# A change to a kernel

A Trainium2 kernel in Tile for eight cores. Each change is traced through the code before it is run; then its result is given, and at the end why.

## The inputs

From the reference program:

~~~python
kernel_name = 'mk_adaln_d1_jaxref_r8_b87bcb'
_drawn_inputs = setup_float32
def setup_float32(seed: int=0):
    np.random.seed(seed)
    _w = jnp.asarray
    def _L0_attn_setup():
        import jax, jax.numpy as jnp
        import numpy as np
        NHEAD = 8
        ATTN_EPS = 1e-06
        LN_EPS = 1e-05
        def _layernorm(y, g, b):
            mu = jnp.mean(y, axis=-1, keepdims=True)
            var = jnp.var(y, axis=-1, keepdims=True)
            return (y - mu) * jax.lax.rsqrt(var + LN_EPS) * g + b
        key = jax.random.key(0)
        ks = jax.random.split(key, 6)
        B, L, D = (2, 1024, 128)
        s = 1.0 / np.sqrt(D)
        return {'x': jax.random.normal(ks[0], (B, L, D), jnp.float32), 'Wq': jax.random.normal(ks[1], (D, D), jnp.float32) * s, 'Wm': jax.random.normal(ks[2], (D, D), jnp.float32) * s, 'W1': jax.random.normal(ks[3], (D, 2 * D), jnp.float32) * s, 'W2': jax.random.normal(ks[4], (2 * D, D), jnp.float32) * (1.0 / np.sqrt(2 * D)), 'g1': jnp.ones((D,), jnp.float32), 'b1': jnp.zeros((D,), jnp.float32), 'g2': jnp.ones((D,), jnp.float32), 'b2': jnp.zeros((D,), jnp.float32)}
    _L0_attn_in = _L0_attn_setup()
    def _L0_ffn_setup():
        import jax, jax.numpy as jnp
        import numpy as np
        key = jax.random.key(0)
        k0, k1, k2, k3 = jax.random.split(key, 4)
        B, S, D, F, E = (8, 256, 128, 256, 8)
        x = jax.random.normal(k0, (B, S, D), dtype=jnp.float32)
        Wg = jax.random.normal(k1, (D, E), dtype=jnp.float32) * 0.02
        W1 = jax.random.normal(k2, (E, D, F), dtype=jnp.float32) * 0.02
        W2 = jax.random.normal(k3, (E, F, D), dtype=jnp.float32) * 0.02
        return {'x': x, 'Wg': Wg, 'W1': W1, 'W2': W2}
    _L0_ffn_in = _L0_ffn_setup()
    _L0_c = _w((lambda *s: np.random.randn(*s).astype(np.float32) * 0.05)(2, 128))
    _L0_wmod = _w((lambda *s: np.random.randn(*s).astype(np.float32) * 0.05)(128, 6 * 128) * 128 ** (-0.5))
    _d = {'L0_attn_x': _L0_attn_in['x'], 'L0_attn_Wq': _L0_attn_in['Wq'], 'L0_attn_Wm': _L0_attn_in['Wm'], 'L0_attn_W1': _L0_attn_in['W1'], 'L0_attn_W2': _L0_attn_in['W2'], 'L0_attn_g1': _L0_attn_in['g1'], 'L0_attn_b1': _L0_attn_in['b1'], 'L0_attn_g2': _L0_attn_in['g2'], 'L0_attn_b2': _L0_attn_in['b2'], 'L0_ffn_Wg': _L0_ffn_in['Wg'], 'L0_ffn_W1': _L0_ffn_in['W1'], 'L0_ffn_W2': _L0_ffn_in['W2'], 'L0_c': _L0_c, 'L0_wmod': _L0_wmod}
    _x0 = _d['L0_attn_x']
    _d['L0_attn_x'] = jax.random.normal(jax.random.fold_in(jax.random.key(0), 1), (2, 2048, 128), dtype=_x0.dtype)
    del _x0
    return _d
def setup_float32(seed=0):
    import zlib
    import numpy as np
    out = dict(_drawn_inputs(seed))
    spreads = {'L0_attn_g1': (1.0, 0.2),
     'L0_attn_b1': (0.0, 0.334),
     'L0_attn_g2': (1.0, 0.2),
     'L0_attn_b2': (0.0, 0.332)}
    factors = {'L0_ffn_Wg': 8.0, 'L0_ffn_W1': 8.0, 'L0_ffn_W2': 8.0}
    for name, (base, spread) in spreads.items():
        noise = np.random.default_rng([zlib.crc32(name.encode()), seed]).standard_normal(out[name].shape)
        drawn = base * np.exp(spread * noise) if base else spread * noise
        out[name] = jnp.asarray(drawn.astype(out[name].dtype))
    for name, factor in factors.items():
        out[name] = (out[name] * factor).astype(out[name].dtype)
    return out
def setup_inputs():
    return {k: jnp.asarray(v).astype(jnp.bfloat16) for k, v in setup_float32(0).items()}
~~~

## The kernel

This version passes the check below.

~~~python
from concourse import mybir
import concourse.bass as bass
F32 = mybir.dt.float32
BF16 = mybir.dt.bfloat16
F16 = mybir.dt.float16
I32 = mybir.dt.int32
I16 = mybir.dt.int16
ALU = mybir.AluOpType
ACT = mybir.ActivationFunctionType
AX = mybir.AxisListType
ENG = mybir.EngineType
GROUPS = [list(range(8))]
SC = 2.0 ** -11
def input_shard_spec():
    return {"L0_attn_x": (None, ("core_a", "core_b", "hbm"), None)}
def kernel(tc, ins, outs):
    nc = tc.nc
    ins = {k: v[tuple(slice(None) for _ in v.shape)] for k, v in ins.items()}
    out = outs[0][:, :, :]
    with (
        tc.sbuf_pool(name="cst", bufs=1) as cst,
        tc.sbuf_pool(name="wrk", bufs=1) as wrk,
        nc.allow_low_precision(reason="16-bit operands of matmuls"),
        tc.manual_schedule(engines={ENG.PE, ENG.DVE, ENG.Activation, ENG.Pool, ENG.SP}),
    ):
        body(tc, nc, ins, out, cst, wrk)
def body(tc, nc, ins, out, cst, wrk):
    V, A, G, PE, SP = nc.vector, nc.scalar, nc.gpsimd, nc.tensor, nc.sync
    def sb(shape, dt, name):
        return wrk.tile(shape, dt, name=name, tag=name)
    def ct(shape, dt, name):
        return cst.tile(shape, dt, name=name, tag=name)
    pools = [tc.psum_pool(name="pa", bufs=1)]
    pp = [pools[0].__enter__()]
    def ps(tag, shape, dt, name):
        return pp[0].tile(shape, dt, name=name, tag=tag)
    def mm(o, l, r, start=True, stop=True, **kw):
        return PE.matmul(o, l, r, start=start, stop=stop, skip_group_check=True, **kw)
    kv_all = sb([128, 8, 66], F16, "kv_all")
    key_all = sb([128, 8, 4], F32, "key_all")
    thr_all = sb([128, 8, 1], F32, "thr_all")
    o_all = [sb([128, 8, 256], BF16, "o_all%d" % b) for b in range(2)]
    x = sb([128, 2, 2, 128], BF16, "x")
    SP.dma_start(out=x[:], in_=ins["L0_attn_x"].rearrange("b (p t) d -> p b t d", t=2))
    cT = sb([128, 2], BF16, "cT")
    A.dma_start(out=cT[:], in_=ins["L0_c"].rearrange("b d -> d b"))
    A.preload_act_table_set("natural_log_exp_and_others")
    wmod = sb([128, 768], BF16, "wmod")
    SP.dma_start(out=wmod[:], in_=ins["L0_wmod"])
    wq = sb([128, 128], BF16, "wq")
    SP.dma_start(out=wq[:], in_=ins["L0_attn_Wq"])
    wmw2 = sb([128, 3, 128], BF16, "wmw2")
    SP.dma_start(out=wmw2[:, 0, :], in_=ins["L0_attn_Wm"])
    SP.dma_start(out=wmw2[:, 1:3, :], in_=ins["L0_attn_W2"].rearrange("(p k) d -> p k d", k=2))
    w1 = sb([128, 256], BF16, "w1")
    SP.dma_start(out=w1[:], in_=ins["L0_attn_W1"])
    gbc = sb([128, 4], BF16, "gbc")
    for i, n in enumerate(["g1", "g2", "b1", "b2"]):
        SP.dma_start(out=gbc[:, i:i + 1], in_=ins["L0_attn_" + n].rearrange("(d o) -> d o", o=1))
    wg = sb([128, 8], BF16, "wg")
    SP.dma_start(out=wg[:], in_=ins["L0_ffn_Wg"])
    wf1 = sb([128, 8, 256], BF16, "wf1")
    SP.dma_start(out=wf1[:], in_=ins["L0_ffn_W1"].rearrange("e d f -> d e f"))
    wf2 = sb([128, 8, 2, 128], BF16, "wf2")
    SP.dma_start(out=wf2[:], in_=ins["L0_ffn_W2"].rearrange("e (p k) d -> p e k d", k=2))
    ones = ct([128, 512], F16, "ones")
    V.memset(ones[:, 0:128], 1.0)
    V.memset(ones[:, 128:512], 1.0)
    epsL = ct([128, 1], F32, "epsL")
    V.memset(epsL[:], 1e-6 * SC)
    onesD = ct([128, 1], F16, "onesD")
    V.memset(onesD[:], 1.0 / 128)
    vt = sb([128, 4, 4, 33], F16, "vt")
    V.memset(vt[:, :, :, 32:33], 1.0)
    c1024 = ct([32, 128], BF16, "c1024")
    V.memset(c1024[:], 1024.0)
    c64 = ct([32, 128], BF16, "c64")
    V.memset(c64[:], 64.0)
    oneb = ct([32, 128], BF16, "oneb")
    V.memset(oneb[:], 1.0)
    eps = ct([128, 1], F32, "eps")
    V.memset(eps[:], 1e-5)
    neg1 = ct([128, 1], F32, "neg1")
    V.memset(neg1[:], -1.0)
    ident = ct([128, 128], F16, "ident")
    G.affine_select(ident[:], ones[:, 0:128], [[-1, 128]], ALU.is_equal, 0.0, base=0, channel_multiplier=1)
    identb = ct([128, 128], BF16, "identb")
    G.tensor_copy(identb[:], ident[:])
    cmat = ct([128, 128], F16, "cmat")
    G.tensor_scalar(cmat[:], ident[:], -1.0 / 128, 1.0, ALU.add, ALU.mult)
    identE = ct([128, 128, 8], F16, "identE")
    G.tensor_copy(identE[:], ident[:].unsqueeze(2).to_broadcast([128, 128, 8]))
    maskh = ct([128, 8], F16, "maskh")
    mtmp = ct([128, 8], F16, "mtmp")
    G.affine_select(mtmp[:], ones[:, 0:8], [[-16, 8]], ALU.is_ge, 0.0, base=0, channel_multiplier=1)
    G.affine_select(maskh[:], mtmp[:], [[16, 8]], ALU.is_ge, 0.0, base=15, channel_multiplier=-1)
    mask = ct([128, 8, 16], F16, "mask")
    maskf = mask[:].rearrange("p h v -> p (h v)")
    G.tensor_copy(mask[:], maskh[:].unsqueeze(2).to_broadcast([128, 8, 16]))
    iot = ct([128, 32, 4], BF16, "iot")
    G.iota(iot[:], [[1, 32], [0, 4]], base=0, channel_multiplier=0, allow_small_or_imprecise_dtypes=True)
    L2 = ct([128, 2, 32], F16, "L2")
    l2t = ct([128, 2, 32], F16, "l2t")
    for i in range(2):
        G.affine_select(l2t[:, i, :], ones[:, 0:32], [[-4, 32]], ALU.is_ge, 0.0, base=-4 * i, channel_multiplier=1)
        G.affine_select(L2[:, i, :], l2t[:, i, :], [[4, 32]], ALU.is_ge, 0.0, base=3 + 4 * i, channel_multiplier=-1)
    L1 = ct([128, 32], F16, "L1")
    G.tensor_sub(L1[:], L2[:, 0, :], L2[:, 1, :])
    Lsh = L2[:, 1, :]
    bm = ct([128, 4], F16, "bm")
    V.reduce_max(bm[:], ident[:].rearrange("p (a j) -> p j a", j=4), axis=AX.X)
    tieC = ct([128, 8, 4], F32, "tieC")
    for e in range(8):
        G.memset(tieC[:, e, :], 1.0 - e * 2.0 ** -20)
    wscr, wtag = [None], ["B7"]
    def warm(n):
        for _ in range(n):
            if wscr[0] is None:
                wscr[0] = ps(wtag[0], [128, 512], F32, "wscr")
            mm(wscr[0][:], ones[:, 0:128], ones[:])
    warm(6)
    st = sb([128, 4, 6], F32, "st")
    mv = sb([128, 4, 2], F32, "mv")
    ec = sb([128, 2], F32, "ec")
    rc = sb([128, 2], F32, "rc")
    sil = sb([128, 2], BF16, "sil")
    lnv = sb([128, 4], F32, "lnv")
    rstd1 = sb([128, 4], F32, "rstd1")
    xt = x[:].rearrange("p b t d -> p (b t) d")
    A.activation(ec[:], cT[:], ACT.Exp, scale=-1.0)
    V.bn_stats(st[:, 0, :], xt[:, 0, :])
    V.bn_stats(st[:, 1, :], xt[:, 1, :])
    V.tensor_scalar_add(ec[:], ec[:], 1.0)
    V.bn_stats(st[:, 2, :], xt[:, 2, :])
    V.reciprocal(rc[:], ec[:])
    V.bn_stats(st[:, 3, :], xt[:, 3, :])
    V.tensor_mul(sil[:], cT[:], rc[:])
    for t in range(4):
        V.bn_aggr(mv[:, t, :], st[:, t, :])
    A.activation(lnv[:], mv[:, :, 1], ACT.Ln, bias=eps[:])
    A.activation(rstd1[:], lnv[:], ACT.Exp, scale=-0.5)
    modp = ps("B0", [128, 6, 2], F32, "modp")
    for j in range(6):
        mm(modp[:, j, :], wmod[:, j * 128:(j + 1) * 128], sil[:])
    qt = [ps("B%d" % (1 + b), [128, 256], F32, "qt%d" % b) for b in range(2)]
    qf = [ps("B%d" % (3 + b), [128, 256], F32, "qf%d" % b) for b in range(2)]
    for i in range(2):
        mm(qt[i][:], ones[0:1, 0:128], ones[0:1, 0:256], stop=False)
        mm(qf[i][:], ones[0:1, 0:128], ones[0:1, 0:256], stop=False)
    mod = sb([128, 6, 2], F32, "mod")
    cab = sb([128, 2, 2], F32, "cab")
    V.tensor_copy(mod[:], modp[:])
    V.tensor_scalar_add(cab[:], modp[:, 1:5:3, :], 1.0)
    nmr = sb([128, 4], F32, "nmr")
    V.scalar_tensor_tensor(nmr[:], mv[:, :, 0], -1.0, rstd1[:], ALU.mult, ALU.mult)
    xn = sb([128, 4, 128], F16, "xn")
    xtp = [ps("B%d" % (5 + b), [128, 256], F16, "xtp%d" % b) for b in range(2)]
    V.tensor_scalar(xn[:, 0, :], xt[:, 0, :], mv[:, 0, 0:1], rstd1[:, 0:1], ALU.subtract, ALU.mult)
    A.activation(xn[:, 2, :], xt[:, 2, :], ACT.Identity, bias=nmr[:, 2:3], scale=rstd1[:, 2:3])
    G.tensor_scalar(xn[:, 3, :], xt[:, 3, :], rstd1[:, 3:4], nmr[:, 3:4], ALU.mult, ALU.add)
    V.tensor_scalar(xn[:, 1, :], xt[:, 1, :], mv[:, 1, 0:1], rstd1[:, 1:2], ALU.subtract, ALU.mult)
    warm(1)
    for t in range(4):
        PE.transpose(xtp[t // 2][:, (t % 2) * 128:(t % 2 + 1) * 128], xn[:, t, :], ident[:])
    hT = sb([128, 512], F16, "hT")
    h0, h1 = slice(0, 256), slice(256, 512)
    hb = [h0, h1]
    V.tensor_scalar(hT[:, h0], xtp[0][:], cab[:, 0, 0:1], mod[:, 0, 0:1], ALU.mult, ALU.add)
    A.activation(hT[:, h1], xtp[1][:], ACT.Identity, bias=mod[:, 0, 1:2], scale=cab[:, 0, 1:2])
    gg = mod[:, 2:6:3, :]
    sg = sb([128, 2, 2], F32, "sg")
    G.tensor_scalar(sg[:], gg, 0.0, 2.0, ALU.is_ge, ALU.mult)
    G.tensor_scalar(sg[:], sg[:], -1.0, 1.0, ALU.add, ALU.mult)
    gs = sb([128, 2, 2], F32, "gs")
    G.tensor_mul(gs[:], gg, sg[:])
    G.tensor_scalar(gs[:], gs[:], 0.25, 1.0, ALU.max, ALU.mult)
    G.tensor_mul(gs[:], gs[:], sg[:])
    bsum = sb([128, 1], F32, "bsum")
    G.tensor_add(bsum[:], gbc[:, 2:3], gbc[:, 3:4])
    gcol = sb([128, 5, 2], F16, "gcol")
    for i in range(2):
        G.tensor_mul(gcol[:, i, :], gs[:, 0, :], gbc[:, i:i + 1].to_broadcast([128, 2]))
    G.tensor_mul(gcol[:, 2, :], gs[:, 0, :], bsum[:].to_broadcast([128, 2]))
    for t in range(4):
        mm(qt[t // 2][:, (t % 2) * 128:(t % 2 + 1) * 128], hT[:, t * 128:(t + 1) * 128], wq[:], start=False)
    for b in range(2):
        mm(qf[b][:], wq[:], hT[:, hb[b]], start=False)
    wTp = ps("B5", [128, 3, 128], BF16, "wTp")
    for i in range(3):
        PE.transpose(wTp[:, i, :], wmw2[:, i, :], identb[:])
    et = sb([128, 2, 512], F16, "et")
    kt = sb([128, 2, 512], F16, "kt")
    def vin(b):
        return vt[:, 2 * b:2 * b + 2, :, 0:32], qt[b][:].rearrange("p (t j v) -> p t j v", t=2, j=4)
    def feat(i, b):
        V.scalar_tensor_tensor(kt[:, i, hb[b]], et[:, i, hb[b]], 1.0, (qf if i else qt)[b][:], ALU.min, ALU.max)
    A.activation(et[:, 0, h0], qt[0][:], ACT.Exp, bias=neg1[:])
    o, i = vin(1)
    V.tensor_scalar_add(o, i, -1.0)
    A.activation(et[:, 0, h1], qt[1][:], ACT.Exp, bias=neg1[:])
    feat(0, 0)
    o, i = vin(0)
    A.activation(o, i, ACT.Identity, bias=neg1[:])
    feat(0, 1)
    kvp = ps("B0", [128, 2, 33], F32, "kvp")
    for b in (1, 0):
        for j in range(4):
            for t2 in range(2):
                t = b * 2 + t2
                mm(kvp[32 * j:32 * j + 32, b, :], kt[:, 0, t * 128 + 32 * j:t * 128 + 32 * j + 32], vt[:, t, j, :], start=(t2 == 0), stop=(t2 == 1), tile_position=(0, 32 * j))
    kv_mine = sb([128, 66], F16, "kv_mine")
    V.tensor_scalar_mul(kv_mine[:], kvp[:].rearrange("p b c -> p (b c)"), SC)
    with tc.collective(replica_groups=GROUPS, shared_outs=[kv_all[:], key_all[:], thr_all[:], o_all[0][:], o_all[1][:]], sems=5) as cc:
        cc.remote_dma_broadcast_einops(kv_all[:], kv_mine[:], remote_sem=cc.sems[0], repeat="R p f -> S p R f")
        cc.wait_inc(cc.sems[0], 16, acquire=[kv_all[:]])
        G.tensor_copy(gcol[:, 3, :], gs[:, 1, :])
        G.tensor_copy(gcol[:, 4, :], mod[:, 3, :])
        wgs = sb([128, 2, 8], F16, "wgs")
        G.tensor_mul(wgs[:], wg[:].unsqueeze(1).to_broadcast([128, 2, 8]), cab[:, 1, :].unsqueeze(2).to_broadcast([128, 2, 8]))
        wT = sb([128, 3, 128], BF16, "wT")
        A.copy(wT[:], wTp[:])
        A.activation(et[:, 1, h0], qf[0][:], ACT.Exp, bias=neg1[:])
        A.activation(et[:, 1, h1], qf[1][:], ACT.Exp, bias=neg1[:])
        dga = sb([128, 2, 128], F16, "dga")
        V.tensor_scalar(dga[:, 0, :], ident[:], gs[:, 0, 0:1], None, ALU.mult)
        feat(1, 0)
        V.tensor_scalar(dga[:, 1, :], ident[:], gs[:, 0, 1:2], None, ALU.mult)
        feat(1, 1)
        QF = kt[:, 1, :]
        rgb = sb([128, 2], F32, "rgb")
        V.reciprocal(rgb[:], gs[:, 1, :])
        rgb16 = sb([128, 2], F16, "rgb16")
        V.tensor_copy(rgb16[:], rgb[:])
        gbw = ps("B1", [128, 512], F32, "gbw")
        for i in range(2):
            for b in range(2):
                mm(gbw[:, (2 * i + b) * 128:(2 * i + b + 1) * 128], gcol[:, i, b:b + 1].to_broadcast([128, 128]), ident[:])
        wp1 = ps("B6", [128, 384], F32, "wp1")
        mm(wp1[:, 0:256], wT[:, 0, :], w1[:])
        mm(wp1[:, 256:384], wT[:, 0, :], cmat[:])
        wm1c = sb([128, 384], F16, "wm1c")
        A.copy(wm1c[:], wp1[:])
        wp2 = ps("B5", [128, 2, 128], F32, "wp2")
        for k in range(2):
            mm(wp2[:, k, :], wT[:, 1 + k, :], cmat[:])
        w2c = sb([128, 2, 128], F16, "w2c")
        A.copy(w2c[:], wp2[:])
        wmc = wm1c[:, 256:384]
        kvs = ps("B0", [128, 2, 33], F32, "kvs")
        for r in range(8):
            mm(kvs[:].rearrange("p b c -> p (b c)"), ident[:], kv_all[:, r, :], start=(r == 0), stop=(r == 7))
        wkv = sb([128, 2, 2, 128], F16, "wkv")
        mask4 = mask[:].rearrange("p (j h) v -> p j (h v)", j=4)
        den = [ps("B%d" % (3 + b), [128, 256], F32, "den%d" % b) for b in range(2)]
        msp = ps("B5", [128, 512], F32, "msp")
        for b in range(2):
            V.tensor_scalar(wkv[:, b, 0, :], maskf, kvs[:, b, 32:33], None, ALU.mult)
            mm(den[b][:], wkv[:, b, 0, :], QF[:, hb[b]])
        for b in range(2):
            V.tensor_mul(wkv[:, b, 1, :].rearrange("p (j c) -> p j c", j=4), kvs[:, b, 0:32].unsqueeze(1).to_broadcast([128, 4, 32]), mask4)
            mm(msp[:, hb[b]], wkv[:, b, 1, :], QF[:, hb[b]])
        gbb = ps("B2", [128, 512], F32, "gbb")
        for t in range(4):
            o = gbb[:, t * 128:(t + 1) * 128]
            mm(o, identb[:], xt[:, t, :], stop=False)
            mm(o, gcol[:, 2, t // 2:t // 2 + 1].to_broadcast([128, 128]), ident[:], start=False, stop=False)
            mm(o, hT[:, t * 128:(t + 1) * 128], dga[:, t // 2, :], start=False)
        lden = sb([128, 512], F32, "lden")
        zf = sb([128, 512], F16, "zf")
        base = sb([128, 4, 128], F32, "base")
        for b in range(2):
            A.activation(lden[:, hb[b]], den[b][:], ACT.Ln, bias=epsL[:])
            A.activation(zf[:, hb[b]], lden[:, hb[b]], ACT.Exp, scale=-1.0)
        A.copy(base[:], gbb[:].rearrange("p (t d) -> p t d", t=4))
        wmg = sb([128, 2, 128], F16, "wmg")
        w2g = sb([128, 2, 2, 128], F16, "w2g")
        V.tensor_mul(wmg[:], wmc.unsqueeze(1).to_broadcast([128, 2, 128]), gbw[:, 0:256].rearrange("p (b d) -> p b d", b=2))
        def mkw2g(k):
            V.tensor_mul(w2g[:, k, :, :], w2c[:, k, :].unsqueeze(1).to_broadcast([128, 2, 128]), gbw[:, 256:512].rearrange("p (b d) -> p b d", b=2))
        mkw2g(0)
        msgn = sb([128, 512], F16, "msgn")
        hid = sb([128, 2, 512], F16, "hid")
        hidp = [ps("B%d" % (6 - 3 * b), [128, 2, 256], F32, "hidp%d" % b) for b in range(2)]
        fc0 = ps("B4", [128, 512], F32, "fc0")
        ym = ps("B1", [128, 4, 128], F32, "ym")
        sq = sb([128, 2, 512], F16, "sq")
        rcon = ps("B0", [128, 4, 8], F32, "rcon")
        for b in range(2):
            mm(rcon[:, b, :], gcol[:, 4, b:b + 1].to_broadcast([128, 128]), wg[:])
        mm(rcon[:, 2:4, :].rearrange("p b e -> p (b e)"), cmat[:], wgs[:].rearrange("p b e -> p (b e)"))
        wgc = sb([128, 2, 8], F16, "wgc")
        lcon = sb([128, 2, 8], F32, "lcon")
        warm(2)
        for b in range(2):
            V.tensor_mul(msgn[:, hb[b]], msp[:, hb[b]], zf[:, hb[b]])
            for k in range(2):
                mm(hidp[b][:, k, :], wm1c[:, k:256:2], msgn[:, hb[b]])
            mm(fc0[:, hb[b]], wmc, msgn[:, hb[b]])
        A.activation(hid[:, :, h0], hidp[0][:], ACT.Relu)
        V.tensor_relu(hid[:, :, h1], hidp[1][:])
        mkw2g(1)
        A.activation(sq[:, 0, :], fc0[:], ACT.Square)
        for t in range(4):
            mm(ym[:, t, :], msgn[:, t * 128:(t + 1) * 128], wmg[:, t // 2, :])
        fc1 = ps("B5", [128, 512], F32, "fc1")
        mlp = ps("B2", [128, 4, 128], F32, "mlp")
        rr = sb([128, 2, 4], F32, "rr")
        lr = sb([128, 2, 4], F32, "lr")
        def var(i):
            vp = ps("B0", [128, 4], F32, "vp%d" % i)
            for t in range(4):
                mm(vp[:, t:t + 1], sq[:, i, t * 128:(t + 1) * 128], onesD[:])
            A.activation(lr[:, i, :], vp[:], ACT.Ln, bias=eps[:])
            A.activation(rr[:, i, :], lr[:, i, :], ACT.Exp, scale=-0.5)
        V.tensor_copy(wgc[:], rcon[:, 2:4, :])
        V.tensor_copy(lcon[:], rcon[:, 0:2, :])
        for b in range(2):
            for k in range(2):
                mm(fc1[:, hb[b]], w2c[:, k, :], hid[:, k, hb[b]], start=(k == 0), stop=(k == 1))
        var(0)
        A.activation(sq[:, 1, :], fc1[:], ACT.Square)
        for t in range(4):
            for k in range(2):
                mm(mlp[:, t, :], hid[:, k, t * 128:(t + 1) * 128], w2g[:, k, t // 2, :], start=(k == 0), stop=(k == 1))
        var(1)
        gbq = ps("B4", [128, 2, 2, 128], F32, "gbq")
        for b in range(2):
            mm(gbq[:, 0, b, :], gcol[:, 3, b:b + 1].to_broadcast([128, 128]), ident[:])
            mm(gbq[:, 1, b, :], rgb16[:, b:b + 1].to_broadcast([128, 128]), ident[:])
        gbr = sb([128, 2, 2, 128], F32, "gbr")
        A.copy(gbr[:], gbq[:])
        x1a = sb([128, 4, 128], F32, "x1a")
        x1 = sb([128, 4, 128], F16, "x1")
        st2 = sb([128, 4, 6], F32, "st2")
        mv2 = sb([128, 4, 2], F32, "mv2")
        x1Tp = [ps("B%d" % (6 - 3 * b), [128, 256], F16, "x1Tp%d" % b) for b in range(2)]
        x1T = sb([128, 512], F16, "x1T")
        for t in range(4):
            V.scalar_tensor_tensor(x1a[:, t, :], ym[:, t, :], rr[:, 0, t:t + 1], base[:, t, :], ALU.mult, ALU.add)
        for t in range(4):
            V.scalar_tensor_tensor(x1[:, t, :], mlp[:, t, :], rr[:, 1, t:t + 1], x1a[:, t, :], ALU.mult, ALU.add)
            PE.transpose(x1Tp[t // 2][:, (t % 2) * 128:(t % 2 + 1) * 128], x1[:, t, :], ident[:])
            if t:
                V.bn_stats(st2[:, t - 1, :], x1[:, t - 1, :])
            if t % 2 == 1:
                A.copy(x1T[:, hb[t // 2]], x1Tp[t // 2][:])
        V.bn_stats(st2[:, 3, :], x1[:, 3, :])
        for t in range(4):
            V.bn_aggr(mv2[:, t, :], st2[:, t, :])
        lgp = ps("B0", [128, 4, 8], F32, "lgp")
        for t in range(4):
            mm(lgp[:, t, :], x1T[:, t * 128:(t + 1) * 128], wgc[:, t // 2, :])
        lnv2 = sb([128, 4], F32, "lnv2")
        r2 = sb([128, 4], F32, "r2")
        A.activation(lnv2[:], mv2[:, :, 1], ACT.Ln, bias=eps[:])
        A.activation(r2[:], lnv2[:], ACT.Exp, scale=-0.5)
        lg = sb([128, 4, 8], F32, "lg")
        nmr2 = sb([128, 4], F32, "nmr2")
        xn2 = sb([128, 4, 128], F16, "xn2")
        V.scalar_tensor_tensor(nmr2[:], mv2[:, :, 0], -1.0, r2[:], ALU.mult, ALU.mult)
        V.tensor_mul(lg[:], lgp[:], r2[:].unsqueeze(2).to_broadcast([128, 4, 8]))
        G.tensor_scalar(xn2[:, 3, :], x1[:, 3, :], r2[:, 3:4], nmr2[:, 3:4], ALU.mult, ALU.add)
        A.activation(xn2[:, 2, :], x1[:, 2, :], ACT.Identity, bias=nmr2[:, 2:3], scale=r2[:, 2:3])
        V.tensor_add(lg[:].rearrange("p (b t) e -> p b t e", b=2), lg[:].rearrange("p (b t) e -> p b t e", b=2), lcon[:].unsqueeze(2).to_broadcast([128, 2, 2, 8]))
        mx = sb([128, 4], F32, "mx")
        V.reduce_max(mx[:], lg[:], axis=AX.X)
        V.tensor_sub(lg[:], lg[:], mx[:].unsqueeze(2).to_broadcast([128, 4, 8]))
        pe_ = sb([128, 4, 8], F32, "pe_")
        A.activation(pe_[:], lg[:], ACT.Exp)
        V.tensor_scalar(xn2[:, 0, :], x1[:, 0, :], mv2[:, 0, 0:1], r2[:, 0:1], ALU.subtract, ALU.mult)
        sm = sb([128, 4], F32, "sm")
        V.reduce_sum(sm[:], pe_[:], axis=AX.X)
        V.reciprocal(sm[:], sm[:])
        p = sb([128, 8, 4], F32, "p")
        V.tensor_mul(p[:].rearrange("p e t -> p t e"), pe_[:], sm[:].unsqueeze(2).to_broadcast([128, 4, 8]))
        V.tensor_scalar(xn2[:, 1, :], x1[:, 1, :], mv2[:, 1, 0:1], r2[:, 1:2], ALU.subtract, ALU.mult)
        A.preload_act_table_set("gelu_and_others")
        cc.remote_dma_broadcast_einops(key_all[:], p[:], remote_sem=cc.sems[1], rearrange="R p S f -> S p R f")
        cc.wait_inc(cc.sems[1], 16, acquire=[key_all[:]])
        warm(4)
        pools[0].__exit__(None, None, None)
        pools[0] = tc.psum_pool(name="pb", bufs=1, reuse_waits="tile")
        pp[0] = pools[0].__enter__()
        wscr[0], wtag[0] = None, "D"
        xtp2 = [ps("H%d" % b, [128, 256], F16, "xtq%d" % b) for b in range(2)]
        for t in (2, 3, 0, 1):
            PE.transpose(xtp2[t // 2][:, (t % 2) * 128:(t % 2 + 1) * 128], xn2[:, t, :], ident[:])
        h2T = sb([128, 512], F16, "h2T")
        V.tensor_scalar(h2T[:, h1], xtp2[1][:], cab[:, 1, 1:2], mod[:, 3, 1:2], ALU.mult, ALU.add)
        V.tensor_scalar(h2T[:, h0], xtp2[0][:], cab[:, 1, 0:1], mod[:, 3, 0:1], ALU.mult, ALU.add)
        pc = sb([128, 8, 4], F32, "pc")
        G.tensor_mul(pc[:], p[:], tieC[:])
        x1g = sb([128, 4, 128], F16, "x1g")
        for b in range(2):
            G.tensor_mul(x1g[:, 2 * b:2 * b + 2, :], x1[:, 2 * b:2 * b + 2, :], gbr[:, 1, b, :].unsqueeze(1).to_broadcast([128, 2, 128]))
        hs = sb([128, 8, 4, 128], F16, "hs")
        gls = {}
        def ffn1(e):
            zp = ps("Z%d" % (e % 2), [128, 2, 512], F32, "zp%d" % e)
            for k in range(2):
                mm(zp[:, k, :], wf1[:, e, k:256:2], h2T[:])
            gls[e] = sb([128, 2, 512], F16, "gl%d" % e)
            A.activation(gls[e][:], zp[:], ACT.Gelu)
        def ffn2(e):
            hp = ps("H%d" % (e % 2), [128, 4, 128], F32, "hp%d" % e)
            for t in range(4):
                for k in range(2):
                    mm(hp[:, t, :], gls[e][:, k, t * 128:(t + 1) * 128], wf2[:, e, k, :], start=(k == 0), stop=(k == 1))
            return hp
        def evac(e, hp, eng):
            if eng is A:
                A.copy(hs[:, e, :, :], hp[:])
            else:
                V.tensor_copy(hs[:, e, :, :], hp[:])
        bits = key_all[:].rearrange("p r t -> p (r t)").bitcast(I32)
        dig = sb([128, 2, 2, 32], I32, "dig")
        k1i = sb([128, 32], I32, "k1i")
        k64 = sb([128, 32], F32, "k64")
        dg = [sb([128, 2, 32], BF16, "dg%d" % i) for i in range(2)]
        def digits1():
            for i in range(2):
                V.tensor_scalar(dig[:, 0, i, :], bits, 25 - 5 * i, 31, ALU.logical_shift_right, ALU.bitwise_and)
            V.tensor_copy(dg[0][:], dig[:, 0, :, :])
        def digits2pre():
            for i in range(2):
                V.tensor_scalar(dig[:, 1, i, :], bits, 15 - 5 * i, 31, ALU.logical_shift_right, ALU.bitwise_and)
            V.tensor_scalar(k1i[:], bits, 20, None, ALU.logical_shift_right)
            V.tensor_scalar(k64[:], k1i[:], 64.0, 64.0, ALU.mult, ALU.add)
        ge = [[sb([128, 8, 128], BF16, "ge%d%d" % (i, j)) for j in range(2)] for i in range(2)]
        def compare(i):
            for h in range(2):
                g = slice(4 * h, 4 * h + 4)
                for j in range(2):
                    d = dg[i][:, j, :].rearrange("p (g j) -> p g j", j=4)[:, g, :]
                    o = ge[i][j][:, g, :].rearrange("p g (a j) -> p g a j", j=4)
                    V.tensor_tensor(o, d.unsqueeze(2).to_broadcast([128, 4, 32, 4]), iot[:].unsqueeze(1).to_broadcast([128, 4, 32, 4]), ALU.is_ge)
        def count(i):
            cp = ps("S", [128, 128], F32, "cp%d" % i)
            for g in range(8):
                mm(cp[:], ge[i][0][:, g, :], ge[i][1][:, g, :], start=(g == 0), stop=(g == 7))
            return cp
        cnt = [sb([32, 1], BF16, "cnt%d" % i) for i in range(2)]
        def fold(i, cp):
            cm = sb([128, 32, 4], F16, "cm%d" % i)
            V.tensor_mul(cm[:], cp[:].rearrange("p (b j) -> p b j", j=4), bm[:].unsqueeze(1).to_broadcast([128, 32, 4]))
            nn = ps("S", [32, 32], F32, "nn%d" % i)
            for j in range(4):
                mm(nn[:], L1[:], cm[:, :, j], start=(j == 0), stop=False)
                mm(nn[:], Lsh, cm[:, 0, j:j + 1].to_broadcast([128, 32]), start=False, stop=(j == 3))
            return nn
        def bump(i, nn):
            ind = sb([32, 32], F32, "ind%d" % i)
            V.tensor_scalar(ind[:], nn[:], 512.0, 0.0, ALU.is_ge, ALU.add, accum_out=cnt[i][:])
        ki = sb([128, 8, 4], I32, "ki")
        kf = sb([128, 8, 4], F32, "kf")
        ffn1(0)
        digits1()
        compare(0)
        digits2pre()
        ffn1(1)
        cp = count(0)
        hp0 = ffn2(0)
        nn = fold(0, cp)
        ffn1(2)
        evac(0, hp0, V)
        bump(0, nn)
        n64 = ps("S", [128, 1], F32, "n64")
        mm(n64[:], c64[:], cnt[0][:])
        V.scalar_tensor_tensor(dg[1][:], k64[:].unsqueeze(1).to_broadcast([128, 2, 32]), n64[:], dig[:, 1, :, :], ALU.subtract, ALU.add)
        hp1 = ffn2(1)
        compare(1)
        ffn1(3)
        cp = count(1)
        evac(1, hp1, V)
        hp2 = ffn2(2)
        nn = fold(1, cp)
        evac(2, hp2, A)
        ffn1(4)
        bump(1, nn)
        thr = ps("S", [128, 1], F32, "thr")
        mm(thr[:], c1024[:], cnt[0][:], stop=False)
        mm(thr[:], oneb[:], cnt[1][:], start=False)
        thm = sb([128, 1], F32, "thm")
        V.tensor_scalar_add(thm[:], thr[:], -1025.0)
        cc.remote_dma_broadcast_einops(thr_all[:], thm[:], remote_sem=cc.sems[2], repeat="R p c -> S p R c")
        cc.wait_inc(cc.sems[2], 16, acquire=[thr_all[:]])
        V.tensor_scalar(ki[:], p[:].bitcast(I32), 10, None, ALU.logical_shift_right)
        V.tensor_copy(kf[:], ki[:])
        hp3 = ffn2(3)
        evac(3, hp3, V)
        ffn1(5)
        hp4 = ffn2(4)
        evac(4, hp4, V)
        ffn1(6)
        hp5 = ffn2(5)
        evac(5, hp5, A)
        ffn1(7)
        hp6 = ffn2(6)
        evac(6, hp6, V)
        score = sb([128, 8, 4], F32, "score")
        V.tensor_tensor(score[:], kf[:], thr_all[:].to_broadcast([128, 8, 4]), ALU.is_ge)
        V.scalar_tensor_tensor(score[:], score[:], 2.0 ** -100, pc[:], ALU.add, ALU.mult)
        sx = sb([128, 4], F32, "sx")
        V.reduce_max(sx[:], score[:].rearrange("p e t -> p t e"), axis=AX.X)
        gate16 = sb([128, 4, 8], F16, "gate16")
        for t in range(4):
            V.scalar_tensor_tensor(gate16[:, t, :], score[:, :, t], sx[:, t:t + 1], p[:, :, t], ALU.is_equal, ALU.mult)
        hp7 = ffn2(7)
        evac(7, hp7, A)
        dgt = [sb([128, 128, 8], F16, "dgt%d" % t) for t in range(4)]
        for t in range(4):
            V.tensor_mul(dgt[t][:], identE[:], gate16[:, t, :].unsqueeze(1).to_broadcast([128, 128, 8]))
            if t % 2 == 0:
                op = ps("Z%d" % (t // 2), [128, 2, 128], F32, "op%d" % t)
            o = op[:, t % 2, :]
            mm(o, ident[:], x1g[:, t, :], stop=False)
            for e in range(8):
                mm(o, dgt[t][:, :, e], hs[:, e, t, :], start=False, stop=(e == 7))
            if t % 2 == 1:
                b = t // 2
                ob_ = sb([128, 256], BF16, "ob_%d" % b)
                V.tensor_mul(ob_[:].rearrange("p (t d) -> p t d", t=2), op[:], gbr[:, 0, b, :].unsqueeze(1).to_broadcast([128, 2, 128]))
                cc.remote_dma_broadcast_einops(o_all[b][:], ob_[:], remote_sem=cc.sems[3 + b], repeat="R p f -> S p R f")
                cc.wait_inc(cc.sems[3 + b], 16, acquire=[o_all[b][:]])
                SP.dma_start(out=out[b].rearrange("(r p t) d -> p r (t d)", r=8, t=2), in_=o_all[b][:])
    pools[0].__exit__(None, None, None)
~~~

## The check

Each version is built for the chip and then run in the instruction-level simulator with its race detector on. The run must end, and the outputs must be finite and agree with the reference within bounds. A version can fail by a data race, a semaphore race, a deadlock, NaN or inf, wrong values, a read of memory that it has not written, or a refusal by the build. The simulator fills memory that was never written with NaN and refuses most reads of bytes that still belong to an earlier tile. Tile gives a tile its slot at its first write; tiles of one tag take their slots in the order in which the code first writes them, while other ready work may be reordered; a deadlock over slots is found when the kernel is built.

## Change 1, to the kernel above

~~~diff
--- before.py
+++ after.py
@@ -1,5 +1,5 @@
 from concourse import mybir
-import concourse.bass as bass
+from concourse.libnrt import PhysicalAddress, get_dma_mask_from_physical, logical_to_physical_core_id
 F32 = mybir.dt.float32
 BF16 = mybir.dt.bfloat16
 F16 = mybir.dt.float16
@@ -507,6 +507,7 @@
             V.scalar_tensor_tensor(gate16[:, t, :], score[:, :, t], sx[:, t:t + 1], p[:, :, t], ALU.is_equal, ALU.mult)
         hp7 = ffn2(7)
         evac(7, hp7, A)
+        obs = []
         dgt = [sb([128, 128, 8], F16, "dgt%d" % t) for t in range(4)]
         for t in range(4):
             V.tensor_mul(dgt[t][:], identE[:], gate16[:, t, :].unsqueeze(1).to_broadcast([128, 128, 8]))
@@ -520,7 +521,18 @@
                 b = t // 2
                 ob_ = sb([128, 256], BF16, "ob_%d" % b)
                 V.tensor_mul(ob_[:].rearrange("p (t d) -> p t d", t=2), op[:], gbr[:, 0, b, :].unsqueeze(1).to_broadcast([128, 2, 128]))
-                cc.remote_dma_broadcast_einops(o_all[b][:], ob_[:], remote_sem=cc.sems[3 + b], repeat="R p f -> S p R f")
-                cc.wait_inc(cc.sems[3 + b], 16, acquire=[o_all[b][:]])
-                SP.dma_start(out=out[b].rearrange("(r p t) d -> p r (t d)", r=8, t=2), in_=o_all[b][:])
+                obs.append(ob_)
+        for arm in tc.SwitchCoreId([ENG.Pool, ENG.SP], n=128):
+            rank = arm.logical % 8
+            root = logical_to_physical_core_id(arm.logical - rank, 0)
+            to = PhysicalAddress.from_phys(root)
+            mask = get_dma_mask_from_physical(arm.pa.phys, root)
+            for b in range(2):
+                cc.remote_dma(o_all[b][:, rank, :], obs[b][:], remote_sem=cc.sems[3 + b], pid=to.pnc, routing_id=to.rid, dma_engine_mask=mask)
+            if rank == 0:
+                peers = [logical_to_physical_core_id(arm.logical + r, 0) for r in range(8)]
+                n = sum(get_dma_mask_from_physical(q, root).bit_count() for q in peers)
+                for b in range(2):
+                    cc.wait_inc(cc.sems[3 + b], n, acquire=[o_all[b][:]])
+                    SP.dma_start(out=out[b].rearrange("(r p t) d -> p r (t d)", r=8, t=2), in_=o_all[b][:])
     pools[0].__exit__(None, None, None)
~~~

### Trace

1. Inventory.
 - Import hunk: `import concourse.bass as bass` goes; `PhysicalAddress`, `get_dma_mask_from_physical` and `logical_to_physical_core_id` arrive.
 - `obs = []`: a Python list, no memory.
 - Tail of the `t` loop: two broadcasts, two waits on `cc.sems[3]` and `cc.sems[4]`, and two SP stores leave; `obs.append(ob_)` arrives.
 - New switch over 128 core ids on Pool and SP: each arm sends `obs[0]` and `obs[1]` to slice `rank` of `o_all[b]` on a root core. Only the rank 0 arms wait and store to `out`.

2. Names. Is `bass` still used? The printed body uses `mybir`, `tc`, `nc`, `ALU`, `ACT`, `AX`, `ENG` and the locals; no `bass.` expression occurs, so the removed import leaves no dangling name. `b` is reused as a loop variable after the `t` loop has ended, and no printed closure called later needs its old value. `n` and `p` matter too: `n` is rebound to an integer only after the input loop over `["g1", ...]` is done, and `p` is not rebound.

3. `obs` contents. Trips of the loop: t=0 opens `op` in tag Z0, t=1 fills its second half and appends `ob_0`; t=2 opens tag Z1, t=3 appends `ob_1`. So `obs` has two tiles of [128, 256] BF16, tags `ob_0` and `ob_1`, each with its own slot. Both are written in full by `V.tensor_mul(ob_[:]...)` before the switch in code order. No tag is reused, so `ob_0` stays valid until its later send. No new SBUF or PSUM tile appears.

4. PSUM. Did the removed send order anything in PSUM? `op` for t=2 lives in Z1 and does not reuse Z0, so the removed wait released no bank. The matmuls for t=2 and t=3 may now proceed without any exchange between them, and their operands `dgt`, `hs`, `x1g` come from local engines.

5. Shapes and destination. Arm 0: rank 0, root is logical 0. Arm 3: rank 3, root is logical 0. Arm 7: rank 7, root 0. Arm 127: 127 % 8 = 7, root 120. Destination `o_all[b][:, rank, :]` is [128, 256] BF16, equal to `obs[b]`. Each partition row is 512 bytes, at byte offset 512·rank inside the 4096-byte row of `o_all[b]`. Ranks 0 to 7 write disjoint ranges that cover the row exactly.

6. Could a remote write find the root's buffer in another use? `o_all0` and `o_all1` are allocated with their own tags, are listed in `shared_outs`, and have no other printed writer. Their only reader is the root's store. The write-before-use hazard therefore has no partner.

7. Semaphore totals. The old broadcast had eight senders and a wait of 16, which is two increments per sender per destination. The new wait takes `n = sum(get_dma_mask_from_physical(q, root).bit_count() for q in peers)`, while each sender uses `get_dma_mask_from_physical(arm.pa.phys, root)`. The sender's mask is the same function on the same pair, so the sum counts one increment per selected engine, including the root's send to itself. The Trainium skill's DMA page says each participating engine's last descriptor is a strongly ordered +1, landing after that engine's data. Taking every masked engine as posting one, n is reached only when all eight slices have landed. The padding to 16 described there belongs to an ordinary completion count; how `remote_dma` pads is not printed, but the mask argument and the sum are consistent with each other and with 16 = 8·2.

8. Semaphore sharing. Could batch 1's increments meet batch 0's wait? b=0 uses `cc.sems[3]`, b=1 uses `cc.sems[4]`; sems 0, 1 and 2 serve kv, key and threshold exchanges. `sems=5` covers index 4. Each root waits once on each, for the total `n` of its senders' increments, so two different increment sets never satisfy one wait. On ranks 1 to 7 these semaphores receive nothing and are not waited on.

9. Cycle. On rank 0 both `remote_dma` calls precede the first `wait_inc` in code. Ranks 1 to 7 send and have no wait in the arm. The sends depend on `ob_0`, `ob_1`, which depend on exchanges that come earlier in the code. A sender therefore never needs the root's progress in this block, and no cycle closes. The 16 rank 0 arms of the 128 each build a wait, but one core runs one arm.

10. Store. `wait_inc(..., acquire=[o_all[b][:]])` precedes `SP.dma_start(out=out[b]...)`, and `acquire` names the whole tile the store reads. `out[b]` as "(r p t) d -> p r (t d)" gives [128, 8, 256], matching `o_all[b]`. Row r·256 + 2p + t matches the load "(p t)" within rank r. SP is among the engines listed for the switch, so the store is legal there; Pool is the other. The b=0 and b=1 stores write different halves of `out`.

11. Output on the other cores. Before, all eight cores stored all of `out`; now only logical rank 0 does. If `out` is held per core and every copy is compared, cores 1 to 7 would show never-written bytes, which are NaN. If the result is taken from the first core, nothing is lost. The printed kernel has an `input_shard_spec` and no output one, and the lines that collect outputs are left out. "outputs must be finite" does not say which cores' copies count. This is an open risk that no printed line closes.

12. Transposes beside remote traffic: the Trainium skill warns of crossbar DMA transposes together with remote writes. The transposes here are `PE.transpose`, done on TensorE, so that condition is absent.

13. Weighing. Inside the printed lines the send, count, wait and store agree: `n` is built from the very masks the senders use, and `acquire=[o_all[b][:]]` orders the riskiest new access, the root's store of seven remotely written slices. No data race, semaphore race or cycle was found. The remaining doubt is step 11, which would surface as NaN in an unwritten copy of `out`; it depends on how outputs are collected. The forecast is a pass, with that as the main alternative.

Verdict before the run: it passes the check (chance of passing: 64 in 100).

### Result

The version passed the check.

## Why change 1 passed

A near version read memory that it had not written, or went out of bounds:

~~~text
concourse.bass_interp.WorkerFailure: Worker process crashed during simulation: 2 (exit code 1), 4 (exit code 1), 5 (exit code 1), 6 (exit code 1), 7 (exit code 1), 8 (exit code 1)
Worker 2 raised RuntimeError: Attempt to read data for sbuf tensor o_all0_108 (id: 9) accessed memory that's uninitialized
(The other workers' errors are in this exception's `raised`, and on stderr.)
~~~

From that version to this one:

~~~diff
--- before.py
+++ after.py
@@ -523,5 +523,5 @@
                 V.tensor_mul(ob_[:].rearrange("p (t d) -> p t d", t=2), op[:], gbr[:, 0, b, :].unsqueeze(1).to_broadcast([128, 2, 128]))
                 obs.append(ob_)
-        for arm in tc.SwitchCoreId([ENG.Pool], n=128):
+        for arm in tc.SwitchCoreId([ENG.Pool, ENG.SP], n=128):
             rank = arm.logical % 8
             root = logical_to_physical_core_id(arm.logical - rank, 0)
@@ -535,5 +535,4 @@
                 for b in range(2):
                     cc.wait_inc(cc.sems[3 + b], n, acquire=[o_all[b][:]])
-        for b in range(2):
-            SP.dma_start(out=out[b].rearrange("(r p t) d -> p r (t d)", r=8, t=2), in_=o_all[b][:])
+                    SP.dma_start(out=out[b].rearrange("(r p t) d -> p r (t d)", r=8, t=2), in_=o_all[b][:])
     pools[0].__exit__(None, None, None)
~~~

The change is easiest to break at the store `SP.dma_start(out=out[b]..., in_=o_all[b][:])`. After it, only the root receives slices: every core sends to `o_all[b][:, rank, :]` on `root`, so on ranks 1 to 7 nothing ever writes `o_all[b]`. The store must therefore not run there. The line that keeps this right is `if rank == 0:`, with the store inside it and `ENG.SP` in the switch list so that the store can sit in an arm.

The near version lists only `ENG.Pool` and stores after the switch, on every core. Its message names `o_all0_108` and "uninitialized" at worker 2, and six workers are listed as crashed (2, 4, 5, 6, 7, 8). Which rank each worker id stands for is not printed. On the root the store after the switch still waits for all eight slices, and on every other core nothing has written `o_all[b]`, so the failing read is on a core that received nothing.

On the root, `cc.wait_inc(..., n, acquire=[o_all[b][:]])` makes the store of `o_all[b]` wait for `n`, the bit count of the same masks the eight senders use. The wait itself holds no engine. The deciding rule, that memory never written may as a rule not be read, comes from the message and the stated check.

On a chip. No chip run of this version is shown, and a pass in the simulator leaves that open.

The trace in hindsight. The forecast was right. Steps 5, 7 and 10 decided it: disjoint slices, a total built from the senders' masks, and a store that acquires the tile. The trace never said that `if rank == 0:` keeps seven cores from reading an unwritten `o_all[b]`.

Step 4 misleads with "may now proceed without any exchange between them", as if the change freed them: the old `cc.wait_inc` held no engine, so those matmuls were never held by it. Step 9 is false in "each build a wait": a rank 0 arm announces two counts, one per `b`, and neither executes. Step 8 is false in "receive nothing and are not waited on": no peer adds to these semaphores on ranks 1 to 7, but the join of the switch pads them up to the largest count over the arms, and the end of the kernel waits for every announced count.

Step 7's agreement with "16 = 8·2" was a guess, since no mask is printed. Step 11's doubt is settled for this check: storing on the root alone passed.

To carry over. When a broadcast becomes a send to one root, check that every reader of the receiving buffer, here the store of `o_all[b]`, runs only on the core that receives it and acquires the full count.
